# A change to a kernel

A Trainium2 kernel in raw Bass. Each change is traced through the code before it is run; then its result is given, and at the end why.

## The inputs

From the reference program:

~~~python
kernel_name = 'mk_flamingo_gated_d4_seqx_r8_97fbf6'
~~~

The reference program's inputs, by name, type and shape:

~~~text
x: float32 [2, 512, 128]
ctx_1024: float32 [2, 77, 128]
mask_1x1xSxS2_bk1: bool [1, 1, 512, 77]
mask_BxSx1_ik1: int32 [2, 512, 1]
g_xattn: float32 [4]
g_ffn: float32 [4]
L0_xattn_Wq: float32 [128, 128]
L0_xattn_Wk: float32 [128, 128]
L0_xattn_Wv: float32 [128, 128]
L0_xattn_Wp: float32 [128, 128]
L0_xattn_bp: float32 [128]
L0_xattn_lq1: float32 [4]
L0_xattn_lk1: float32 [4]
L0_xattn_lq2: float32 [4]
L0_xattn_lk2: float32 [4]
L0_xattn_subln_w: float32 [8]
L0_ffn_router_w: float32 [128, 8]
L0_ffn_w1: float32 [8, 128, 512]
L0_ffn_w2: float32 [8, 512, 128]
L1_xattn_Wq: float32 [128, 128]
L1_xattn_bq: float32 [128]
L1_xattn_Wk: float32 [128, 128]
L1_xattn_bk: float32 [128]
L1_xattn_Wv: float32 [128, 128]
L1_xattn_bv: float32 [128]
L1_xattn_Wo: float32 [128, 128]
L1_xattn_bo: float32 [128]
L1_ffn_W_r: float32 [128, 128]
L1_ffn_W_k: float32 [128, 128]
L1_ffn_W_v: float32 [128, 128]
L1_ffn_mu_r: float32 [128]
L1_ffn_mu_k: float32 [128]
L2_xattn_Wq: float32 [128, 128]
L2_xattn_bq: float32 [128]
L2_xattn_Wk: float32 [128, 128]
L2_xattn_bk: float32 [128]
L2_xattn_Wv: float32 [128, 128]
L2_xattn_bv: float32 [128]
L2_xattn_Wo: float32 [128, 128]
L2_xattn_bo: float32 [128]
L2_ffn_router_w: float32 [8, 128]
L2_ffn_router_bias: float32 [8]
L2_ffn_sw1: float32 [128, 256]
L2_ffn_sw3: float32 [128, 256]
L2_ffn_sw2: float32 [256, 128]
L2_ffn_ew1: float32 [8, 128, 128]
L2_ffn_ew2: float32 [8, 128, 128]
L3_xattn_Wq: float32 [128, 128]
L3_xattn_bq: float32 [128]
L3_xattn_Wk: float32 [128, 128]
L3_xattn_bk: float32 [128]
L3_xattn_Wv: float32 [128, 128]
L3_xattn_bv: float32 [128]
L3_xattn_Wo: float32 [128, 128]
L3_xattn_bo: float32 [128]
L3_ffn_mosa_router_w: float32 [128, 8]
L3_ffn_mosa_wqkv: float32 [128, 8, 192]
L3_ffn_mosa_wo: float32 [512, 128]
L3_ffn_dense_wqkv: float32 [128, 8, 192]
L3_ffn_dense_wo: float32 [512, 128]
~~~

## The kernel

This version passes the check below. Parts that the changes do not touch are left out, as marked.

~~~python
from contextlib import ExitStack
import numpy as np
import concourse.bass as bass
from concourse import mybir
F32 = mybir.dt.float32
I32 = mybir.dt.int32
U8 = mybir.dt.uint8
ALU = mybir.AluOpType
ACT = mybir.ActivationFunctionType
AX = mybir.AxisListType
D = 128
B = 2
T = 512
N = B * T
NT = N // 128
TB = T // 128
SK = 77
# ... lines 18 to 20 left out
EPS = 1e-5
# ... lines 22 to 24 left out
ATTN = [dict(layer=0, nsub=4, nh=8, qd=32, mrow=32, scale=0.5),
        dict(layer=2, nsub=2, nh=8, qd=64, mrow=64, scale=8 ** -0.5),
        dict(layer=3, nsub=2, nh=4, qd=64, mrow=64, scale=128 ** -0.5)]
for _c in ATTN:
    _c["rows"] = _c["nh"] * SK
# ... lines 30 to 36 left out
HP = 64
# ... lines 38 to 41 left out
for _b in range(B):
    SPARSE += [(_b, s) for s in ("gather", "angles", "turn0", "swapped", "qk", "v", "turn1", "scores", "turn2",
                                 "weights", "turn3", "sums", "out0", "out1")]
# ... lines 45 to 47 left out
def slot(u, j):
    n = 3 * (u - FIRST_SPARSE) + j
    return SLOTS[n] if 0 <= n < len(SLOTS) else (0, None)
def signals(c):
    units = B * c["nsub"]
    parts = units * len(c["chunks"])
    first = B if c["layer"] == 0 else 0
# ... lines 55 to 62 stand in the diff
def columns(*widths):
    at, out = 0, {}
    for name, w in widths:
        out[name] = (at, at + w)
        at += w
    out["_"] = at
    return out
CONST = columns(("ident", 128), ("center", 128), ("tri", 128), ("ones", 128), ("mean", 1),
                ("head8", 16), ("head8mean", 16), ("block8", 128), ("firstw", 64), ("slot0", 64),
# ... lines 72 to 78 left out
def constants():
    c = np.zeros((128, CONST["_"]), np.float32)
# ... lines 81 to 84 left out
    put("ident", np.eye(128))
# ... lines 86 to 90 left out
    put("head8mean", (p[:, None] // 8 == np.arange(16)) / 8.0)
# ... lines 92 to 105 left out
    d = np.zeros((128, CONST3["_"]), np.float32)
# ... lines 107 to 120 left out
    def minus(nh, copies):
        m = np.zeros((nh, copies, nh, SK), np.float32)
        for h in range(nh):
            m[h, :, h] = -1.0
        return m.reshape(nh, -1)
    return {"const": c, "const3": d,
            "minus0": minus(8, 8), "minus1": minus(8, 4), "minus2": minus(4, 4)}
def build(nc, A, out):
    with ExitStack() as ctx:
# ... lines 130 to 136 left out
        PS = ctx.enter_context(nc.psum_tensor("PS", [128, 8, 512], F32))
        cst = sb("cst", [128, CONST["_"]])
        cst3 = sb("cst3", [128, CONST3["_"]])
        cols = sb("cols", [128, COLS["_"]])
        rows = sb("rows", [1, ROWS["_"]])
# ... lines 142 to 164 left out
        def C(name, p=128):
            lo, hi = CONST[name]
            return cst[0:p, lo:hi]
# ... lines 168 to 176 left out
        ident = C("ident")
        sq = sb("sq", [128, B, T])
# ... lines 179 to 185 left out
        small = sb("small", [128, 16])
# ... lines 187 to 193 left out
        va8 = sb("va8", [128, B, 2, 5, 72])
        VA = [va8, va8, sb("va16", [128, B, 2, 3, 68])]
        PTB = sb("PTB", [128, 8, T])
        QA = PTB[:].rearrange("p (b s) t -> p b s t", b=B)
        mx = sb("mx", [128, B, 4, TB, 8])
        PT = sb("PT", [128, 4, T])
        OT = sb("OT", [128, B, 2, T])
# ... lines 201 to 207 stand in the diff
        rmsr = sb("rmsr", [128, B, TB, 16])
        yb = sb("yb", [128, B, T])
        keep = wmoe[:, E * F:E * F + 5 * T].rearrange("p (c t) -> p c t", c=5)
        mbias = sb("mbias", [128, TB, SK])
# ... lines 212 to 218 stand in the diff
        eo = sb("eo", [128, 2, 128])
        destb = sq[:].rearrange("p b t -> p (b t)")
        gateb = xc[:].rearrange("p b t -> p (b t)")
        kf = sb("kf", [SK, B, 128])
        vs = sb("vs", [SK, B, 128])
        kvm = sb("kvm", [128, B, 128])
        ksh = sb("ksh", [128, B, 16])
        rt = sb("rt", [128, 10, 64])
        QK = [wmoe[:, 0:4 * T].rearrange("p (j t) -> p j t", j=4),
              wmoe[:, 4 * T:8 * T].rearrange("p (j t) -> p j t", j=4), PTB[:, 4:8]]
        AVT = wmoe[:, 8 * T:16 * T].rearrange("p (b n t) -> p b n t", b=B, n=4)
        GT = [sq[:, 0, :], sq[:, 1, :], xc[:, 0, :], xc[:, 1, :]]
        xg = att[:, 0, :]
        sqk = OT[0:64, 0]
        spv = OT[0:64, 1]
        spp = att[0:64, 1, :]
# ... lines 235 to 257 left out
        lot = {name: n for n, group in enumerate(loads) for name, _ in group}
        @block.sync
        def _(sp):
            for n, group in enumerate(loads):
# ... lines 262 to 265 left out
                for name, dst in group:
                    if name == "minus0":
                        sp.wait_ge(S("pool_set"), 1)
                    shape, src = dst.shape, A[name]
# ... lines 270 to 273 left out
                    sp.dma_start(dst, src).then_inc(S(f"loaded_{n}"), 16)
# ... lines 275 to 281 left out
        class Chain:
            def __init__(self, eng, name):
                self.eng, self.name, self.n = eng, name, 0
            def __call__(self, ins):
                self.n += 1
                ins.then_inc(S(self.name), 1)
# ... lines 288 to 290 left out
        def _(pe):
            def mm(o, l, r, start=True, stop=True):
                return nc.tensor.matmul(o, l, r, start=start, stop=stop, skip_group_check=True)
            def ln_centre(i, b):
# ... lines 295 to 298 left out
                mm(PS[:, centre_bank(i, b), :], C("center"), xb[b]).then_inc(S("ln_centered"), 1)
# ... lines 300 to 304 left out
            def ln_spread(i, b):
                pe.wait_ge(S("ln_rstd"), 2 * i + b + 1)
                for t in range(TB):
                    last = nc.tensor.transpose(PS[:, 2 * b + 1, t * 128:(t + 1) * 128],
                                               rstd[:, b, t:t + 1].to_broadcast([128, 128]), ident)
# ... lines 310 to 314 left out
            def context(a, w, vbias):
                c = ATTN[a]
                nsub, qd, chunks = c["nsub"], c["qd"], c["chunks"]
                s_ = lambda n: S("at_" + n)
                arrived(pe, *(["ctx", "wa0"] if a == 0 else [f"wa{c['layer']}"]))
                for s in range(nsub):
# ... lines 321 to 332 left out
            def attention(a, i, w):
                c = ATTN[a]
                nsub, nh, qd, mr = c["nsub"], c["nh"], c["qd"], c["mrow"]
# ... lines 336 to 341 left out
                for b in range(B):
# ... lines 343 to 345 left out
                    else:
                        if b == 1:
                            pe.wait_ge(s_("v_placed"), before(a, "v_placed") + 2)
                        for s in range(nsub):
                            mm(PS[0:qd, 4 + 2 * b + s, :], w[:, 0, s * qd:(s + 1) * qd], h[b]).then_inc(s_("query"), 1)
                units = [(b, s) for b in range(B) for s in range(nsub)]
# ... lines 352 to 354 left out
                def scores(u):
                    b, s = units[u]
                    if s == 0:
                        pe.wait_ge(s_("k_built"), before(a, "k_built") + nsub * (b + 1))
                        pe.wait_ge(s_("q_placed"), before(a, "q_placed") + nsub * (b + 1))
# ... lines 360 to 367 left out
                def maxima(u):
                    b, s = units[u]
                    pe.wait_ge(s_("max_taken"), before(a, "max_taken") + TB * (u + 1))
                    if u == 0:
                        pe.wait_ge(s_("q_placed"), before(a, "q_placed") + nsub * B)
                    for name, n in cleared(u):
                        pe.wait_ge(s_(name), before(a, name) + n)
                    for t in range(TB):
                        last = nc.tensor.transpose(PS[0:nh, 7, t * 128:(t + 1) * 128], mx[:, b, s, t, 0:nh], ident)
                    last.then_inc(s_("max_rows"), 1)
# ... lines 378 to 385 stand in the diff
                    pe.wait_ge(s_("max_placed"), before(a, "max_placed") + u + 1)
                    def pv(j):
                        g = u * nc_ + j
                        m = chunks[j][1]
# ... lines 390 to 397 stand in the diff
                        if g >= 2:
                            pe.wait_ge(s_("probs"), before(a, "probs") + g - 1)
                        mm(PS[0:m, 4 + g % 2, :], KA[a][:, b, s, c0:c0 + m],
                           QA[:, b, s, :]).then_inc(s_("shifted"), 1)
                        if j >= 1:
                            pv(j - 1)
                        if j == 2 and u + 1 < len(units):
                            maxima(u + 1)
                        elif j >= 1:
                            step()
# ... lines 408 to 462 stand in the diff
                    if todo:
                        todo.pop(0)()
                scores(0)
                maxima(0)
                for u in range(len(units)):
                    if u + 1 < len(units):
                        scores(u + 1)
                    unit[0] = u + 1
                    weigh(u)
# ... lines 472 to 480 stand in the diff
                pe.wait_ge(s_("y_placed"), before(a, "y_placed") + B)
            def moe():
                arrived(pe, "rw0")
                for b in range(B):
                    if b == 0:
                        ln_centre(1, 1)
# ... lines 487 to 490 left out
                    for t in range(TB):
                        n = b * TB + t
                        nc.tensor.transpose(PS[:, 4 + b, t * 128:(t + 1) * 128], h[b][:, t * 128:(t + 1) * 128], ident)
# ... lines 494 to 499 left out
                mm(PS[:, 7, 0:64], C("tri"), rt[:, 3, :], stop=False)
                mm(PS[:, 7, 0:64], C("ones"), rt[:, 4, :], start=False).then_inc(S("moe_cum"), 1)
                for t in range(NT):
                    pe.wait_ge(S("moe_G"), t + 1)
                    for k in range(2):
                        last = mm(PS[:, k, :], htok[:, t, :], G[:, t % 2, k * 512:(k + 1) * 512],
# ... lines 506 to 510 left out
                for t in range(NT):
                    last = nc.tensor.transpose(PS[:, 4 + t // 4, (t % 4) * 128:(t % 4) * 128 + 128],
                                               r8t[:, 5, t:t + 1].to_broadcast([128, 128]), ident)
                last.then_inc(S("moe_slots"), 1)
                for t in range(NT):
                    last = nc.tensor.transpose(PS[:, 6 + t // 4, (t % 4) * 128:(t % 4) * 128 + 128],
                                               r8t[:, 6, t:t + 1].to_broadcast([128, 128]), ident)
# ... lines 518 to 537 left out
                def combine(e):
                    pe.wait_ge(S("moe_eo"), e + 1)
                    pe.wait_ge(S("moe_GT"), e + 1)
                    for k in range(2):
                        last = mm(PS[:, 2 + k, :], eo[:, e % 2, :], G[:, e % 2, k * 512:(k + 1) * 512],
                                  start=(e == 0), stop=(e == E - 1))
                    last.then_inc(S("moe_combined"), 1)
# ... lines 545 to 552 left out
            def linear():
# ... lines 554 to 581 left out
                for b in range(B):
                    pe.wait_ge(S("lin_att"), b + 1)
                    mm(PS[:, 6 + b, :], wa1[:, 3, :], att[:, b, :]).then_inc(S("lin_proj"), 1)
            def rwkv():
                layernorm(3)
                arrived(pe, "wf1")
                for b in range(B):
# ... lines 589 to 591 left out
                    mm(PS[:, 5 + 2 * b, :], wf1[:, 1, :], sq[:, b, :]).then_inc(S("mix_up"), 1)
                for b in range(B):
                    pe.wait_ge(S("mix_k2"), b + 1)
                    mm(PS[:, 2 * b, :], wf1[:, 2, :], att[:, b, :]).then_inc(S("mix_v"), 1)
            def experts():
                arrived(pe, "sw13", "sw2", "ew1", "ew2")
                def ups(n):
# ... lines 599 to 605 left out
                    else:
                        e = j - 2
                        mm(PS[:, 2 + n % 2, :], ew1[:, e, :], h[b]).then_inc(S("ex_up"), 1)
                        for t in range(TB):
                            at = (b * TB + t) * 8 + e
# ... lines 611 to 637 left out
            def final_layer():
# ... lines 639 to 683 left out
                def weigh(u, k):
# ... lines 685 to 690 left out
                    at = hd // 2 * 192 + hd % 2 * 64
                    mm(PS[:, 6, k * 128:512], VD[b * TB + k][:, at:at + 128], PTB[:, g % 4, k * 128:512],
                       start=(k == 0), stop=(k == 3)).then_inc(S("d_weighed"), 1)
                def dens(p):
                    if p == NU // 2 - 1:
                        pe.wait_ge(S("d_den"), NU)
                    for t in range(TB):
                        last = mm(PS[:, 0, 2 * t:2 * t + 2], dend[:, p % 2, t * 128:(t + 1) * 128], ident[:, 0:128:64])
                    last.then_inc(S("d_dens"), 1)
                def spread(p):
                    pe.wait_ge(S("d_wide"), p + 1)
                    for t in range(TB):
                        last = nc.tensor.transpose(PS[:, 1, t * 128:(t + 1) * 128], wide[:, t * 128:(t + 1) * 128], ident)
                    last.then_inc(S("d_spread"), 1)
                def sparse(b, s):
# ... lines 706 to 711 left out
                    heads = [slice(hd * 64, hd * 64 + 64) for hd in range(8)]
# ... lines 713 to 796 left out
                for u in range(NU):
# ... lines 798 to 814 left out
                    if z == 1 and r > 0:
                        dens(r - 1)
# ... lines 817 to 821 left out
                    if z == 1 and r > 0:
                        spread(r - 1)
                    sparse(*slot(u, 2))
                pe.wait_ge(S("d_normed"), NU // 2 - 1)
                dens(NU // 2 - 1)
                spread(NU // 2 - 1)
# ... lines 828 to 837 left out
        def _(act):
            A_ = nc.scalar.activation
            def ln_squares(i, b):
                act.wait_ge(S("ln_centered"), 2 * i + b + 1)
                A_(sq[:, b, :], PS[:, centre_bank(i, b), :], ACT.Square).then_inc(S("ln_act"), 1)
# ... lines 843 to 846 left out
            def context(a, kbias, kfunc, obias):
                c = ATTN[a]
                nsub, qd = c["nsub"], c["qd"]
                s_ = lambda n: S("at_" + n)
                act.wait_ge(s_("keys"), before(a, "keys") + 1)
                if a > 0:
                    act.wait_ge(s_("k_built"), before(a, "k_built"))
                    A_(small[:, 11 + a:12 + a], PS[:, KBANK[a], 400:401], ACT.Identity, bias=V(obias))
                for s in range(nsub):
                    src = PS[0:qd, KBANK[a] + s // 2, (s % 2) * 154:(s % 2) * 154 + 154]
                    dst = kT[0:qd, s, :]
                    if a > 0:
                        last = A_(dst, src, kfunc, bias=V(kbias, qd, s))
                    else:
                        last = nc.scalar.copy(dst, src)
                last.then_inc(s_("k_placed"), 1)
            def attention(a, i, qbias):
                c = ATTN[a]
                nsub, nh, qd, mr = c["nsub"], c["nh"], c["qd"], c["mrow"]
# ... lines 866 to 870 left out
                for b in range(B):
                    for s in range(nsub):
# ... lines 873 to 876 left out
                        else:
                            act.wait_ge(s_("query"), before(a, "query") + nsub * b + s + 1)
                            A_(QA[0:qd, b, s, :], PS[0:qd, 4 + 2 * b + s, :], ACT.Identity,
                               bias=V(qbias, qd, s)).then_inc(s_("q_placed"), 1)
                units = [(b, s) for b in range(B) for s in range(nsub)]
                chunks = c["chunks"]
                def place(u):
# ... lines 884 to 892 stand in the diff
                        A_(rmsr[:, b, :, :], rms[:, b, :].rearrange("p (t n) -> p t n", t=TB),
                           ACT.Sqrt).then_inc(s_("rms_r"), 1)
                def project(b):
                    act.wait_ge(s_("projected"), before(a, "projected") + b + 1)
                    A_(yb[:, b, :], PS[:, 7, :], ACT.Identity,
                       bias=V("bp") if a == 0 else small[:, 11 + a:12 + a]).then_inc(s_("y_placed"), 1)
                todo = []
                def step():
                    if todo:
                        todo.pop(0)()
                nothing = lambda: None
                place(0)
                for u, (b, s) in enumerate(units):
                    for j, (c0, m) in enumerate(chunks):
# ... lines 907 to 910 left out
                        A_(PT[0:m, g % 4, :], PS[0:m, 4 + g % 2, :], ACT.Exp,
                           scale=c["scale"]).then_inc(s_("probs"), 1)
                        if j == 2 and u + 1 < len(units):
                            place(u + 1)
                        elif j >= 1:
                            step()
                    if len(chunks) == 3:
# ... lines 918 to 927 stand in the diff
            def moe():
                ln_squares(1, 1)
                for b in range(B):
                    act.wait_ge(S("moe_logits"), b + 1)
                    nc.scalar.copy(htok[:, b * TB:(b + 1) * TB, :],
                                   PS[:, 4 + b, :].rearrange("p (t f) -> p t f", t=TB)).then_inc(S("moe_htok"), 1)
                act.wait_ge(S("moe_diff"), 1)
                A_(rt[:, 2, :], rt[:, 1, :], ACT.Exp).then_inc(S("moe_exp"), 1)
# ... lines 936 to 943 left out
                for e in range(E):
# ... lines 945 to 947 left out
                    A_(hid[:, e % 2, :], PS[:, 4 + e % 2, :], ACT.Gelu_apprx_tanh).then_inc(S("moe_gelu"), 1)
            def linear():
# ... lines 950 to 953 left out
                for b in range(B):
                    act.wait_ge(S("lin_proj"), b + 1)
                    act.wait_ge(S("lin_att"), b + 1)
                    A_(yb[:, b, :], PS[:, 6 + b, :], ACT.Identity, bias=V("bo1")).then_inc(S("lin_y"), 1)
            def rwkv():
                layernorm(3)
                for b in range(B):
                    act.wait_ge(S("mix_up"), 2 * b + 1)
                    A_(yb[:, b, :], PS[:, 4 + 2 * b, :], ACT.Sigmoid).then_inc(S("mix_act"), 1)
                    act.wait_ge(S("mix_up"), 2 * b + 2)
                    A_(PTB[:, b, :], PS[:, 5 + 2 * b, :], ACT.Relu).then_inc(S("mix_act"), 1)
            def experts():
                ln_squares(5, 1)
                act.wait_ge(S("ex_logits"), 1)
                A_(rt[:, 0, :], PS[:, 6, 0:64], ACT.Sigmoid).then_inc(S("ex_sig"), 1)
                for n in range(20):
# ... lines 970 to 972 left out
                    A_(PTB[:, 4 + n % 4, :], PS[:, 2 + n % 2, :],
                       ACT.Silu if n < 4 else ACT.Gelu).then_inc(S("ex_act"), 1)
            def final_layer():
# ... lines 976 to 982 left out
                def router(b):
# ... lines 984 to 986 left out
                    nc.scalar.copy(htok[:, b * TB:(b + 1) * TB, :],
# ... lines 988 to 997 left out
                def sparse(b, s):
# ... lines 999 to 1007 left out
                    elif s == "swapped":
                        act.wait_ge(S("sp_product"), made(b, s))
                        A_(sps[:, 0, :], PS[64:128, 7, 0:8], ACT.Exp, scale=-1.0).then_inc(S("sp_gate"), 1)
                    elif s == "scores":
                        act.wait_ge(S("sp_diff"), b + 1)
                        A_(spp, sdiff, ACT.Exp, scale=HP ** -0.5).then_inc(S("sp_p"), 1)
# ... lines 1014 to 1028 left out
                for u in range(NU):
                    r, z = divmod(u, 2)
                    for k in range(4):
# ... lines 1032 to 1035 left out
                        A_(PTB[:, g % 4, k * 128:512], PS[:, 4 + g % 2, k * 128:512], ACT.Exp,
                           scale=HP ** -0.5).then_inc(S("d_probs"), 1)
# ... lines 1038 to 1054 left out
            A_(tg[:], V("g"), ACT.Tanh).then_inc(S("gates"), 1)
            act.wait_ge(S("lam_dots"), 2)
            A_(small[:, 2:4], small[:, 0:2], ACT.Exp).then_inc(S("gates"), 1)
# ... lines 1058 to 1066 left out
        def _(dve):
            link = Chain(dve, "dve_own")
            v = nc.vector
            def ln_eps(i, b):
                dve.wait_ge(S("ln_var"), 2 * i + b + 1)
                v.tensor_scalar(veps[:, b, :], PS[:, 2 * b + 1, 0:TB], EPS, None, ALU.add).then_inc(S("ln_veps"), 1)
# ... lines 1073 to 1081 left out
            def widen(dst, src, width):
                n = src.shape[2]
                return v.tensor_copy(dst.rearrange("p (t n w) -> p t n w", t=TB, n=n),
                                     src.unsqueeze(3).to_broadcast([128, TB, n, width]))
# ... lines 1086 to 1088 left out
            def context(a):
                c = ATTN[a]
                nh, chunks = c["nh"], c["chunks"]
                s_ = lambda n: S("at_" + n)
                vm = C("vmask8" if nh == 8 else "vmask16").rearrange("p (c f) -> p c f", f=64)
                full = [j for j, (_, m) in enumerate(chunks) if m == 128]
                for b in range(B):
                    dve.wait_ge(s_("values"), before(a, "values") + b + 1)
                    for z in range(2):
                        n = len(full)
                        v.tensor_tensor(VA[a][:, b, z, 0:n, 0:64],
# ... lines 1100 to 1102 left out
                        at = (n % 4) * 128 + z * 64
                        last = v.tensor_tensor(VA[a][0:m, b, z, n, 0:64], PS[0:m, VBANK[a][b] + n // 4, at:at + 64], vm[0:m, n, :],
                                               ALU.mult)
                    last.then_inc(s_("v_placed"), 1)
            def attention(a, i, layer):
                c = ATTN[a]
                nsub, nh, qd = c["nsub"], c["nh"], c["qd"]
# ... lines 1110 to 1114 left out
                units = [(b, s) for b in range(B) for s in range(nsub)]
                def maxima(u):
                    b, s = units[u]
                    for t in range(TB):
# ... lines 1119 to 1122 left out
                        if a == 1:
                            dst = sm[:, n % 2, :].rearrange("p (j h k) -> p j h k", j=2, k=SK)
                            for j in range(2):
                                ins = v.tensor_tensor(dst[:, j], src[:, j],
                                                      mbias[:, t, :].unsqueeze(1).to_broadcast([128, 4, SK]), ALU.add)
                            link(ins)
                            src = dst
                        v.tensor_reduce(mx[:, b, s, t, 0:nh].rearrange("p (j h) -> p j h", h=4), src, AX.X, ALU.max).then_inc(s_("max_taken"), 1)
                def take(u):
                    b, s = units[u]
                    for j, (c0, m) in enumerate(chunks):
                        if a == 1:
                            g = u * len(chunks) + j
                            dve.wait_ge(s_("probs"), before(a, "probs") + g + 1)
                            v.scalar_tensor_tensor(PT[0:m, g % 4, :], PT[0:m, g % 4, :], BIG, keep[0:m, j, :],
                                                   ALU.min, ALU.mult).then_inc(s_("p_masked"), 1)
                        if j >= 1 and not (j == 2 and u + 1 < len(units)):
                            step()
                    if len(chunks) == 3:
# ... lines 1142 to 1182 stand in the diff
                        link(v.tensor_tensor(yb[:, b, :], yb[:, b, :], mask3f[:, b * T:(b + 1) * T], ALU.mult))
                    residual(b, layer)
                todo = []
                def step():
                    if todo:
                        todo.pop(0)()
                maxima(0)
                for u, (b, s) in enumerate(units):
                    if u + 1 < len(units):
                        maxima(u + 1)
# ... lines 1193 to 1206 stand in the diff
            def first_max(vals, out_, tmp, m):
                v3 = lambda t: t.rearrange("p (t e) -> p t e", e=8)
                link(v.tensor_reduce(m, v3(vals), AX.X, ALU.max))
                link(v.tensor_tensor(v3(tmp), v3(vals), m.unsqueeze(2).to_broadcast([128, 8, 8]), ALU.is_equal))
                link(v.tensor_tensor(tmp, tmp, C("firstw"), ALU.mult))
                link(v.tensor_reduce(m, v3(tmp), AX.X, ALU.max))
                link(v.tensor_tensor(v3(out_), v3(tmp), m.unsqueeze(2).to_broadcast([128, 8, 8]), ALU.is_equal))
            v3 = lambda t: t.rearrange("p (t e) -> p t e", e=8)
            def moe():
# ... lines 1216 to 1219 left out
                link(v.tensor_reduce(r8t[:, 0, :], v3(rt[:, 0, :]), AX.X, ALU.max))
                v.tensor_tensor(v3(rt[:, 1, :]), v3(rt[:, 0, :]), r8t[:, 0, :].unsqueeze(2).to_broadcast([128, 8, 8]),
# ... lines 1222 to 1224 left out
                for t in range(1, NT):
                    ins = v.tensor_tensor(rt[:, 4, t * 8:t * 8 + 8], rt[:, 4, t * 8 - 8:t * 8], rt[:, 3, t * 8 - 8:t * 8],
                                          ALU.add)
                    if t < NT - 1:
                        link(ins)
                ins.then_inc(S("moe_prefix"), 1)
                dve.wait_ge(S("moe_exp"), 1)
                link(v.tensor_reduce(r8t[:, 7, :], v3(rt[:, 2, :]), AX.X, ALU.add))
                link(v.reciprocal(r8t[:, 6, :], r8t[:, 7, :]))
                dve.wait_ge(S("moe_cum"), 1)
                link(v.tensor_tensor(rt[:, 6, :], PS[:, 7, 0:64], rt[:, 3, :], ALU.mult))
                link(v.tensor_reduce(r8t[:, 2, :], v3(rt[:, 6, :]), AX.X, ALU.add))
                link(v.tensor_tensor(rt[:, 7, :], C("slot0"), rt[:, 3, :], ALU.mult))
                link(v.tensor_reduce(r8t[:, 3, :], v3(rt[:, 7, :]), AX.X, ALU.add))
# ... lines 1239 to 1254 left out
                for e in range(E):
                    if e >= 2:
                        dve.wait_ge(S("moe_combined"), e - 1)
                    v.tensor_scalar(G[:, e % 2, :], destb[:], C("slotid")[:, e:e + 1], None,
# ... lines 1259 to 1265 left out
            def linear():
# ... lines 1267 to 1273 left out
                v.tensor_tensor(kvm[:], PS[:, 5, 0:256].rearrange("p (b f) -> p b f", b=B),
                                C("block8").unsqueeze(1).to_broadcast([128, B, 128]), ALU.mult)
                v.tensor_tensor(ksh[:], PS[:, 5, 256:288].rearrange("p (b f) -> p b f", b=B),
                                C("head8").unsqueeze(1).to_broadcast([128, B, 16]), ALU.mult).then_inc(S("lin_kvm"), 1)
# ... lines 1278 to 1281 left out
                for b in range(B):
# ... lines 1283 to 1285 left out
                    widen(xc[:, b, :], rmsr[:, b, :, :], 8).then_inc(S("lin_rec"), 1)
                for b in range(B):
                    dve.wait_ge(S("lin_bcast"), b + 1)
                    dve.wait_ge(S("lin_numc"), b + 1)
                    v.tensor_tensor(att[:, b, :], yb[:, b, :], PS[:, 2 * b + 1, :], ALU.mult).then_inc(S("lin_att"), 1)
# ... lines 1291 to 1293 left out
            def rwkv():
# ... lines 1295 to 1301 left out
                for b in range(B):
                    dve.wait_ge(S("mix_act"), 2 * b + 2)
                    v.tensor_tensor(att[:, b, :], PTB[:, b, :], PTB[:, b, :], ALU.mult).then_inc(S("mix_k2"), 1)
# ... lines 1305 to 1342 left out
            def final_layer():
# ... lines 1344 to 1351 left out
                def maxima(u):
# ... lines 1353 to 1355 left out
                    for t in range(TB):
                        ins = v.tensor_reduce(mxd[:, u % 2, t:t + 1], PS[:, t, (3 - t) * 128:512], AX.X, ALU.max)
                    ins.then_inc(S("d_max"), 1)
                def diagonal(u, k):
# ... lines 1360 to 1362 left out
                    v.scalar_tensor_tensor(blk, blk, BIG, C("tri"), ALU.min, ALU.mult).then_inc(S("d_masked"), 1)
# ... lines 1364 to 1368 left out
                def recip(p):
                    dve.wait_ge(S("d_dens"), p + 1)
                    link(v.reciprocal(recd[:], PS[:, 0, 0:2 * TB].rearrange("p (t n) -> p t n", n=2)))
                    widen(wide, recd[:], 64).then_inc(S("d_wide"), 1)
# ... lines 1373 to 1381 left out
                def one_hots(b):
                    for t in range(TB):
                        at = t * 16 + b * 8
# ... lines 1385 to 1389 left out
                def sparse(b, s):
                    def product():
                        dve.wait_ge(S("sp_product"), made(b, s))
                    if s == "columns":
# ... lines 1394 to 1398 left out
                        for t in range(1, TB):
                            ins = v.tensor_tensor(selT[:, 1, t * 16:t * 16 + 16], selT[:, 1, t * 16 - 16:t * 16],
# ... lines 1401 to 1403 left out
                        ins.then_inc(S("sp_taken"), 1)
# ... lines 1405 to 1414 left out
                    elif s == "swapped":
                        product()
                        for j in range(2):
                            ins = v.tensor_tensor(trig[:, 2 + j, :], PS[32 * j:32 * j + 32, 7, :], trig[:, 1, :], ALU.mult)
                        ins.then_inc(S("sp_taken"), 1)
# ... lines 1420 to 1443 left out
                    elif s in ("out0", "out1"):
                        a = int(s[-1])
                        product()
                        for z in range(2):
                            ins = v.tensor_tensor(
# ... lines 1449 to 1452 left out
                        ins.then_inc(S("sp_taken"), 1)
# ... lines 1454 to 1462 left out
                first = QK[0][0:32, 0:4:2, :]
# ... lines 1464 to 1466 left out
                v.tensor_tensor(first, first, den4[:, 0:4:2, :], ALU.add).then_inc(S("d_first"), 1)
# ... lines 1468 to 1499 left out
            v.tensor_reduce(small[:, 0:1], small[:, 8:12], AX.X, ALU.add).then_inc(S("lam_dots"), 1)
            dve.wait_ge(S("lam_dots"), 1)
            link(v.tensor_tensor(small[:, 8:12], V("lq2"), V("lk2"), ALU.mult))
            v.tensor_reduce(small[:, 1:2], small[:, 8:12], AX.X, ALU.add).then_inc(S("lam_dots"), 1)
# ... lines 1504 to 1521 left out
        def _(pool):
# ... lines 1523 to 1527 left out
            def zero_queries(a):
# ... lines 1529 to 1531 left out
                g.memset(QA if a == 0 else QA[c["mrow"]:128, :, 0:c["nsub"]], 0.0).then_inc(S("at_q_zeroed"), 1)
                pool.wait_ge(S("at_q_zeroed"), a + 1)
            def build(a, b):
# ... lines 1535 to 1539 left out
                for s in range(c["nsub"]):
                    g.tensor_tensor(KA[a][0:qd, b, s, :].rearrange("p (n k) -> p n k", k=SK),
                                    kT[0:qd, s, b * SK:(b + 1) * SK].unsqueeze(1).to_broadcast([qd, c["nh"], SK]),
                                    km.unsqueeze(2).to_broadcast([qd, c["nh"], SK]), ALU.mult).then_inc(S("at_k_built"), 1)
# ... lines 1544 to 1675 left out
~~~

## The check

Each version is built for the chip and then run in the instruction-level simulator with its race detector on. The run must end, and the outputs must be finite and agree with the reference within bounds. A version can fail by a data race, a semaphore race, a deadlock, NaN or inf, wrong values, a read of memory that it has not written, or a refusal by the build. The simulator fills memory that was never written with NaN and refuses most reads of bytes that still belong to an earlier tile.

## Change 1, to the kernel above

~~~diff
--- before.py
+++ after.py
@@ -55,8 +55,7 @@
     return dict(q_zeroed=1, keys=1, k_placed=1, values=B, v_placed=B, query=B if c["layer"] == 0 else units, q_placed=units,
                 k_built=units, scores=units * TB, max_taken=units * TB, max_rows=units, max_placed=units,
                 shifted=parts, probs=parts, weighed=parts, p_masked=parts if c["layer"] == 2 else 0, o_taken=units,
-                dens=B, recs=B, rec_bcast=B * c["nsub"] // 2, normed=first, att_raw=first, att_sq=first, rms_ms=first, rms_eps=first, rms_r=first,
-                rms_wide=first, rms_bcast=first, att_done=B, projected=B, y_placed=B)
+                rms_eps=first, rms_r=first, rms_done=first, turned=B, att_done=B, projected=B, y_placed=B)
 POOL_SET = dict(ones=11, iota=12, keep=14, mask3=15, slots=19, last=24)
 def before(a, name):
     return sum(signals(c)[name] for c in ATTN[:a])
@@ -201,7 +200,6 @@
         G = OT[:].rearrange("p b z t -> p b (z t)")
         qf = OT[:, 0]
         den4 = sb("den4", [32, 4, T])
-        den = den4[0:8]
         rec = sb("rec", [128, B, TB, 32])
         att = sb("att", [128, B, T])
         rms = sb("rms", [128, B, 64])
@@ -212,7 +210,6 @@
         sm = wmoe[:, 0:4 * 308].rearrange("p (n k) -> p n k", n=2)
         pool_iota = sb("pool_iota", [128, 1024])
         htok = sb("htok", [128, NT, 128])
-        wider = htok[:].rearrange("p (z t) f -> p z (t f)", z=2)
         r8t = sb("r8t", [128, 10, 8])
         ein = PT[:, 2:4].rearrange("p a t -> p (a t)")
         hid = PT[:, 0:2]
@@ -378,8 +375,7 @@
                 def cleared(u):
                     if u in (0, 1) or u <= nsub:
                         return []
-                    return {(0, 5): [("recs", 1)], (0, 6): [("rms_eps", 1)], (0, 7): [("rms_eps", 1)],
-                            (1, 3): [("recs", 1)], (2, 3): [("recs", 1)]}[a, u]
+                    return {(0, 7): [("y_placed", 1)], (1, 3): [("att_done", 1)], (2, 3): [("att_done", 1)]}.get((a, u), [])
                 def weigh(u):
                     b, s = units[u]
                     nc_ = len(chunks)
@@ -390,8 +386,10 @@
                         pe.wait_ge(s_("p_masked" if a == 1 else "probs"), before(a, "p_masked" if a == 1 else "probs") + g + 1)
                         if j == 0 and u > 0:
                             pe.wait_ge(s_("o_taken"), before(a, "o_taken") + u)
-                        last = mm(PS[0:64 + nh, 6, :], VA[a][0:m, b, s % 2, j, :], PT[0:m, g % 4, :],
-                                  start=(j == 0), stop=(j == nc_ - 1))
+                        w_ = 64 + nh
+                        for t in range(TB):
+                            last = mm(PS[:, 6, t * w_:(t + 1) * w_], PT[0:m, g % 4, t * 128:(t + 1) * 128],
+                                      VA[a][0:m, b, s % 2, j, :], start=(j == 0 and t == 0), stop=(j == nc_ - 1))
                         last.then_inc(s_("weighed"), 1)
                     for j, (c0, m) in enumerate(chunks):
                         g = u * nc_ + j
@@ -408,55 +406,27 @@
                     pv(nc_ - 1)
                     if nc_ == 3:
                         step()
-                def dens(b):
+                def placed(b):
+                    return min(unit[0] + 1, len(units))
+                def turn(b):
+                    if a == 0:
+                        pe.wait_ge(s_("rms_done"), b + 1)
+                    pe.wait_ge(s_("o_taken"), before(a, "o_taken") + nsub * (b + 1))
+                    pe.wait_ge(s_("max_placed"), before(a, "max_placed") + placed(b))
                     if b == 1:
                         pe.wait_ge(s_("y_placed"), before(a, "y_placed") + 1)
-                    pe.wait_ge(s_("o_taken"), before(a, "o_taken") + nsub * (b + 1))
-                    pe.wait_ge(s_("max_placed"), before(a, "max_placed") + min(nsub * (b + 1) + 1, len(units)))
                     for t in range(TB):
-                        for s in range(nsub):
-                            at = t * 32 + s * nh
-                            last = nc.tensor.transpose(PS[:, 7, at:at + nh], den[0:nh, s, t * 128:(t + 1) * 128],
-                                                       ident[0:nh, 0:nh])
-                    last.then_inc(s_("dens"), 1)
-                def spread(b, z):
-                    if z == 0:
-                        pe.wait_ge(s_("recs"), before(a, "recs") + b + 1)
-                    else:
-                        pe.wait_ge(s_("normed"), before(a, "normed") + b + 1)
-                    if z == 0:
-                        pe.wait_ge(s_("max_placed"), before(a, "max_placed") + placed(b))
-                    for t in range(TB):
-                        last = nc.tensor.transpose(PS[:, 7, t * 128:(t + 1) * 128],
-                                                   wider[:, z, t * 128:(t + 1) * 128], ident)
-                    last.then_inc(s_("rec_bcast"), 1)
-                def placed(b):
-                    return min(unit[0] + 1, len(units))
-                def mean_squares(b):
-                    pe.wait_ge(s_("att_sq"), before(a, "att_sq") + b + 1)
-                    for t in range(TB):
-                        last = mm(PS[:, 7, t * 16:(t + 1) * 16], sq[:, b, t * 128:(t + 1) * 128], C("head8mean"))
-                    last.then_inc(s_("rms_ms"), 1)
-                def rms_spread(b):
-                    pe.wait_ge(s_("rms_wide"), before(a, "rms_wide") + b + 1)
-                    pe.wait_ge(s_("max_placed"), before(a, "max_placed") + placed(b))
-                    for t in range(TB):
-                        last = nc.tensor.transpose(PS[:, 7, t * 128:(t + 1) * 128],
-                                                   wider[:, 0, t * 128:(t + 1) * 128], ident)
-                    last.then_inc(s_("rms_bcast"), 1)
+                        last = nc.tensor.transpose(PS[:, 7, t * 128:(t + 1) * 128], OT[:, b, 0, t * 128:(t + 1) * 128],
+                                                   ident)
+                    last.then_inc(s_("turned"), 1)
                 def project(b):
                     pe.wait_ge(s_("att_done"), before(a, "att_done") + b + 1)
                     mm(PS[:, 7, :], w[:, 3, :], att[:, b, :]).then_inc(s_("projected"), 1)
                 def ending(b):
-                    yield lambda: dens(b)
-                    yield lambda: spread(b, 0)
-                    if a == 0:
-                        yield lambda: spread(b, 1)
-                        yield lambda: mean_squares(b)
-                        if b == 0:
-                            for _ in range(3):
-                                yield lambda: None
-                        yield lambda: rms_spread(b)
+                    if a == 0 and b == 0:
+                        for _ in range(4):
+                            yield lambda: None
+                    yield lambda: turn(b)
                     yield lambda: project(b)
                 todo, unit = [], [0]
                 def step():
@@ -472,9 +442,11 @@
                     if units[u][1] == nsub - 1:
                         todo += ending(units[u][0])
                 ln_centre(i + 1, 0)
-                step()
+                if a > 0:
+                    step()
                 ln_variance(i + 1, 0)
-                step()
+                if a > 0:
+                    step()
                 ln_spread(i + 1, 0)
                 while todo:
                     step()
@@ -884,9 +856,6 @@
                     b, s = units[u]
                     act.wait_ge(s_("max_rows"), before(a, "max_rows") + u + 1)
                     nc.scalar.copy(QA[mr:mr + nh, b, s, :], PS[0:nh, 7, :]).then_inc(s_("max_placed"), 1)
-                def square(b):
-                    act.wait_ge(s_("att_raw"), before(a, "att_raw") + b + 1)
-                    A_(sq[:, b, :], att[:, b, :], ACT.Square).then_inc(s_("att_sq"), 1)
                 def root(b):
                     if b == 1:
                         act.wait_ge(s_("rms_eps"), 2)
@@ -918,10 +887,10 @@
                         step()
                     if s == nsub - 1:
                         if a == 0:
-                            todo += [nothing, nothing, lambda b=b: square(b), lambda b=b: root(b)]
-                            todo += [nothing] * (4 if b == 0 else 1) + [lambda b=b: project(b)]
+                            todo += [nothing] * 5 if b == 0 else [lambda: root(1)]
                         else:
-                            todo += [nothing, nothing, lambda b=b: project(b)]
+                            todo += [nothing]
+                        todo += [lambda b=b: project(b)]
                 ln_squares(i + 1, 0)
                 while todo:
                     step()
@@ -1142,41 +1111,38 @@
                         step()
                     dve.wait_ge(s_("weighed"), before(a, "weighed") + len(chunks) * (u + 1))
                     z = s % 2
-                    v.tensor_copy(OT[64 * z:64 * z + 64, b, s // 2, :], PS[0:64, 6, :])
-                    v.tensor_copy(den[0:nh, s, :], PS[64:64 + nh, 6, :]).then_inc(s_("o_taken"), 1)
-                def reciprocals(b):
-                    dve.wait_ge(s_("dens"), before(a, "dens") + b + 1)
-                    link(v.reciprocal(rec[:, b, :, 0:nsub * nh],
-                                      PS[:, 7, 0:128].rearrange("p (t n) -> p t n", t=TB)[:, :, 0:nsub * nh]))
-                    for z in range(nsub // 2):
-                        ins = widen(wider[:, z, :], rec[:, b, :, 2 * z * nh:2 * (z + 1) * nh], 64 // nh)
-                    ins.then_inc(s_("recs"), 1)
-                def normalise(b):
-                    dve.wait_ge(s_("rec_bcast"), before(a, "rec_bcast") + nsub // 2 * b + 1)
+                    o = PS[:, 6, 0:TB * (64 + nh)].rearrange("p (t n) -> p t n", t=TB)
+                    heads = lambda t: t.rearrange("p t (n f) -> p t n f", n=nh)
+                    link(v.reciprocal(rec[:, b, :, 0:nh], o[:, :, 64:64 + nh]))
+                    share = rec[:, b, :, 0:nh].unsqueeze(3).to_broadcast([128, TB, nh, 64 // nh])
+                    dst = OT[:, b, 0, :].rearrange("p (t f) -> p t f", t=TB)[:, :, 64 * z:64 * z + 64]
+                    if s < 2:
+                        v.tensor_tensor(heads(dst), heads(o[:, :, 0:64]), share, ALU.mult).then_inc(s_("o_taken"), 1)
+                    else:
+                        second = OT[:, b, 1, 0:TB * 64].rearrange("p (t f) -> p t f", t=TB)
+                        link(v.tensor_tensor(heads(second), heads(o[:, :, 0:64]), share, ALU.mult))
+                        v.scalar_tensor_tensor(dst, second, small[:, 4:5], dst, ALU.mult, ALU.add).then_inc(s_("o_taken"), 1)
+                def mean_squares(b):
+                    dve.wait_ge(s_("o_taken"), nsub * (b + 1))
+                    link(v.tensor_tensor(OT[:, b, 1, :], OT[:, b, 0, :], OT[:, b, 0, :], ALU.mult))
+                    link(v.tensor_reduce(rms[:, b, :], OT[:, b, 1, :].rearrange("p (n f) -> p n f", f=8), AX.X, ALU.add))
+                    ins = v.tensor_scalar(rms[:, b, :], rms[:, b, :], 1.0 / 8.0, EPS, ALU.mult, ALU.add)
+                    if b == 1:
+                        link(ins)
+                        ins = v.reciprocal(rms[:, b, :], rms[:, b, :])
+                    ins.then_inc(s_("rms_eps"), 1)
+                def scale(b):
+                    dve.wait_ge(s_("rms_r"), b + 1)
+                    sums = OT[:, b, 0, :].rearrange("p (n f) -> p n f", f=8)
+                    v.tensor_tensor(sums, sums, rmsr[:, b, :, :].rearrange("p t n -> p (t n)").unsqueeze(2)
+                                    .to_broadcast([128, 64, 8]), ALU.mult).then_inc(s_("rms_done"), 1)
+                def place(b):
+                    dve.wait_ge(s_("turned"), before(a, "turned") + b + 1)
                     if a == 0:
-                        v.tensor_tensor(OT[:, b, 0, :], OT[:, b, 0, :], PS[:, 7, :], ALU.mult).then_inc(s_("normed"), 1)
-                        dve.wait_ge(s_("normed"), before(a, "normed") + b + 1)
+                        ins = v.tensor_scalar(att[:, b, :], PS[:, 7, :], small[:, 5:6], None, ALU.mult)
                     else:
-                        v.tensor_tensor(att[:, b, :], OT[:, b, 0, :], PS[:, 7, :], ALU.mult).then_inc(s_("att_done"), 1)
-                def combine(b):
-                    dve.wait_ge(s_("rec_bcast"), before(a, "rec_bcast") + 2 * b + 2)
-                    link(v.tensor_tensor(OT[:, b, 1, :], OT[:, b, 1, :], PS[:, 7, :], ALU.mult))
-                    v.scalar_tensor_tensor(att[:, b, :], OT[:, b, 1, :], small[:, 4:5], OT[:, b, 0, :],
-                                           ALU.mult, ALU.add).then_inc(s_("att_raw"), 1)
-                def root(b):
-                    dve.wait_ge(s_("rms_ms"), before(a, "rms_ms") + b + 1)
-                    if b == 0:
-                        v.tensor_scalar(rms[:, b, :], PS[:, 7, 0:64], EPS, None, ALU.add).then_inc(s_("rms_eps"), 1)
-                    else:
-                        link(v.tensor_scalar(rms[:, b, :], PS[:, 7, 0:64], EPS, None, ALU.add))
-                        v.reciprocal(rms[:, b, :], rms[:, b, :]).then_inc(s_("rms_eps"), 1)
-                def repeat(b):
-                    dve.wait_ge(s_("rms_r"), before(a, "rms_r") + b + 1)
-                    widen(wider[:, 0, :], rmsr[:, b, :, :], 8).then_inc(s_("rms_wide"), 1)
-                def scale(b):
-                    dve.wait_ge(s_("rms_bcast"), before(a, "rms_bcast") + b + 1)
-                    v.scalar_tensor_tensor(att[:, b, :], att[:, b, :], small[:, 5:6], PS[:, 7, :], ALU.mult,
-                                           ALU.mult).then_inc(s_("att_done"), 1)
+                        ins = v.tensor_copy(att[:, b, :], PS[:, 7, :])
+                    ins.then_inc(s_("att_done"), 1)
                 def add(b):
                     dve.wait_ge(s_("y_placed"), before(a, "y_placed") + b + 1)
                     if a == 2:
@@ -1193,14 +1159,15 @@
                     take(u)
                     if s == nsub - 1:
                         if a == 0:
-                            idle = [lambda b: None] * 2 if b == 0 else []
-                            todo += [lambda f=f, b=b: f(b) for f in
-                                     [reciprocals, normalise, combine, root] + idle + [repeat, scale, add]]
-                        else:
-                            todo += [lambda f=f, b=b: f(b) for f in (reciprocals, normalise, add)]
-                step()
+                            mean_squares(b)
+                            todo += [lambda: None] * 3 if b == 0 else []
+                            todo += [lambda b=b: scale(b)]
+                        todo += [lambda b=b: place(b), lambda b=b: add(b)]
+                if a > 0:
+                    step()
                 ln_eps(i + 1, 0)
-                step()
+                if a > 0:
+                    step()
                 ln_scale(i + 1, 0)
                 while todo:
                     step()
~~~

### Trace

1. Hunks in order.
- `signals`: drops `dens`, `recs`, `rec_bcast`, `normed`, `att_raw`, `att_sq`, `rms_ms`, `rms_wide`, `rms_bcast`; adds `rms_done`, `turned`.
- Buffers: aliases `den` and `wider` go.
- PE `cleared`: new table for the bank 7 gate of `maxima`.
- PE `pv`: four matmuls per chunk, token-major, into bank 6, all 128 partitions.
- PE `dens`, `spread`, `mean_squares`, `rms_spread` go; `turn` (bank 7) comes; `ending` is rescheduled.
- PE tail: two `step()` calls only for `a > 0`.
- ACT: `square` goes; `todo` changes.
- DVE `take`: divides out of bank 6 into `OT`, using `rec`; new `mean_squares`, `scale`, `place`.
- DVE loop and tail: new schedule.

2. Bank 6 flags. `start=(j == 0 and t == 0)` is true once per unit. The Trainium skill's PSUM page states that the first such matmul clears the bits of the whole bank on the written quadrants, and that a later matmul without the flag overwrites where the bit is clear. With nh=8, `w_` is 72 and t=0..3 covers columns 0..287; with nh=4, 68 and 0..271. Both fit 512 columns. At j=0, t=1..3 find clear bits and overwrite; at j=1 all four add. The regions are disjoint columns of one output partition range, so the accumulation holds.

3. Operand shapes of `pv`. The stationary operand is `PT[0:m, g % 4, t*128:(t+1)*128]`, m by 128; the moving operand is `VA[a][0:m, b, s % 2, j, :]`, m by 72 or 68. The output is 128 tokens by 72 or 68. The partitions of both operands start at 0. `weighed` is still incremented once per chunk, on the t=3 matmul, and matmuls complete in program order, so it covers all four.

4. DVE `take`. `link(v.reciprocal(rec[:, b, :, 0:nh], o[:, :, 64:64 + nh]))` precedes the multiply. The multiply has one PSUM input, `o`, and one SBUF input, `share`. Its dims are [128, 4, 8, 8] (nh=8) or [128, 4, 4, 16] (nh=4). Could unit u+1's reciprocal overwrite `rec` while unit u's multiply still reads it? PE's unit u+1 waits `o_taken` at `before + u + 1` before j=0, and DVE waits for that unit's `weighed`. The order is closed.

5. Units with s of 2 and 3 (a=0 only). `second` is written under `link`, then `scalar_tensor_tensor(dst, second, small[:, 4:5], dst, ...)` adds to the half that s-2 wrote. That earlier write incremented `o_taken`, which the later `weighed` implies. The writer of `small[:, 4:5]` is in left-out lines, so its time is not judged.

6. RMS for a=0. `OT[:, b, 0, :]` viewed as 64 groups of 8 gives n = t*16 + feature//8, matching `rms`, 64 wide, and `rmsr`, TB by 16. `1.0 / 8.0` and `EPS` give the mean square plus epsilon. For b=1, `reciprocal` follows `link(ins)` and ACT's `root(1)` takes the square root. For b=0, no printed ACT call makes `rms_r`; the printed `A_(rmsr...` is indented under `if b == 1:`, so ACT never made it for b=0 before either. The maker is in left-out lines.

7. Bank 7 schedule for a=0, 8 units, taking five chunks (616 rows at 128). `ending(0)` is queued after `weigh(3)`: four idles, turn, project. `weigh(4)` steps at j=1,3,4: three idles. `weigh(5)`: j=1 the fourth idle; j=2 `maxima(6)`; j=3 `turn(0)`; j=4 `project(0)`. In `weigh(5)`, `unit[0]` is 6, so `placed` is 7. ACT's seventh `max_placed` is `place(6)`, which needs `max_rows` 7, already issued by `maxima(6)`. Then `weigh(6)` j=2 issues `maxima(7)`, gated on `y_placed` 1. DVE runs three idles in `take(4)`, then scale, place, add in `take(5)`. ACT has five idles, then project at the third step of its u=5 trip. These meet.

8. a=0, batch 1. After `weigh(7)`, `turn(1)` waits `rms_done` 2, `o_taken` 8, `max_placed` min(9, 8) = 8 and `y_placed` 1. ACT runs `ln_squares` then `root(1)`; DVE runs `ln_eps`, `ln_scale`, then scale, place, add. PE issues the layer-norm pieces before `turn(1)`, as the two skipped `step()` calls imply. No cycle appears in the printed lines.

9. Bank 7 schedule for a=1: nsub=2, 4 units, no idles on PE. After `weigh(1)`, `todo += ending(0)` gives [turn(0), project(0)]. The loop then sets `unit[0] = u + 1`, that is 3, and runs `weigh(2)`. At j=1, `j == 2` is false, so `elif j >= 1: step()` calls `turn(0)`. Which count does it ask for? `placed(b)` returns `min(unit[0] + 1, len(units))` = min(4, 4) = 4, so PE waits `max_placed >= before + 4`, with `before` equal to 8: 12.

10. Who supplies the fourth a=1 increment? ACT's `place(3)`, issued at j=2 of its u=2 trip, after `act.wait_ge(s_("max_rows"), before(a, "max_rows") + u + 1)` with u=3, so `max_rows` 12. That comes only from `last.then_inc(s_("max_rows"), 1)` in `maxima(3)`. PE calls `maxima(u + 1)` with u=2 at j=2 of `weigh(2)`, after the j=1 step in its own queue. PE is therefore parked in `turn(0)` on a value that needs an instruction behind it.

11. Could anything else lift the semaphore? `max_placed` is incremented only by `place` among the printed lines, once per unit: 8 in a=0, then place(0), place(1), place(2), giving 11. The removed `dens(b)` asked for `min(nsub * (b + 1) + 1, len(units))` = 3 at this same j=1 position, and in a=1 only the later `spread` used `placed`, after `maxima(3)`. Moreover the new `cleared` entry (1, 3) makes `maxima(3)` wait `att_done` 1, which needs `turned` from `turn(0)`; turn is meant to precede `maxima(3)`, yet waits for its consequence. The cycle is closed in both directions.

12. a=2: 4 units, three chunks; `weigh(1)` ends with `step()` while its todo is still empty, since `ending(0)` is appended afterwards. `weigh(2)` j=1 again runs `turn(0)` with count 4 before `maxima(3)`. It would have the same cycle, though a=1 is met first.

13. Weighing. The token-major matmuls, normalisation and a=0 schedule hold in what is printed. The a=1 wait is unsatisfiable on every schedule, since it follows PE's program order alone. The forecast is that the first attention layer gets through and PE then stops for ever in `turn(0)` of the second, a deadlock.

Verdict before the run: it deadlocks (chance of passing: 4 in 100).

### Result

The version deadlocked.

~~~text
DeadlockException: Deadlock detected!
simulate(): machine quiescent with 51 timeline(s) still parked — deadlock:
  core 0 I-1115: parked on SemWait { wait: SyncWait { sync_type: semaphore, id: 129, ant_name: Some("at_max_placed"), wait_mode: sem_ge_imm, wait_value: Some(12), wait_reg: None }, receive_overhead_ns: 29 }
  core 0 I-2814: parked on SemWait { wait: SyncWait { sync_type: semaphore, id: 130, ant_name: Some("at_shifted"), wait_mode: sem_ge_imm, wait_value: Some(53), wait_reg: None }, receive_overhead_ns: 4 }
  core 0 I-3880: parked on SemWait { wait: SyncWait { sync_type: semaphore, id: 135, ant_name: Some("at_turned"), wait_mode: sem_ge_imm, wait_value: Some(3), wait_reg: None }, receive_overhead_ns: 7 }
[cut]
~~~

## Trying a fix

Steps 9 to 11 found it: I-1115 is `turn(0)` waiting `at_max_placed` for 12 before `maxima(3)`; 53 and 3 are waits behind it. `placed` must count maxima already issued, also for step 12. `project(0)`, now directly after `maxima(3)`, needs that count before overwriting bank 7.

~~~diff
--- before.py
+++ after.py
@@ -373,4 +373,5 @@
                         last = nc.tensor.transpose(PS[0:nh, 7, t * 128:(t + 1) * 128], mx[:, b, s, t, 0:nh], ident)
                     last.then_inc(s_("max_rows"), 1)
+                    unit[0] = u + 1
                 def cleared(u):
                     if u in (0, 1) or u <= nsub:
@@ -408,5 +409,5 @@
                         step()
                 def placed(b):
-                    return min(unit[0] + 1, len(units))
+                    return unit[0]
                 def turn(b):
                     if a == 0:
@@ -422,4 +423,5 @@
                 def project(b):
                     pe.wait_ge(s_("att_done"), before(a, "att_done") + b + 1)
+                    pe.wait_ge(s_("max_placed"), before(a, "max_placed") + placed(b))
                     mm(PS[:, 7, :], w[:, 3, :], att[:, b, :]).then_inc(s_("projected"), 1)
                 def ending(b):
@@ -438,5 +440,4 @@
                     if u + 1 < len(units):
                         scores(u + 1)
-                    unit[0] = u + 1
                     weigh(u)
                     if units[u][1] == nsub - 1:
~~~

In a=1 and a=2 `turn(0)` now asks for 3 local placements, already reachable, and `project(0)` for 4, which `place(3)` supplies without waiting for `projected`. In a=0 `turn(0)` still asks for 7. The order `turn`, `place`, `maxima(3)`, `place(3)`, `project` closes. Left are a fault in unseen lines or in later layers that the stop hid, and an unseen reader of `unit`, which is unlikely. Chance of passing: 85 in 100.

The patched version passed the check.

The pass confirms that PE now gets through both later attention layers, in each of which the code puts `turn(0)` ahead of `maxima(3)`; the patched version was not run on a chip. This cures the fault and keeps the whole change. In those layers the new wait holds `project(0)` only until ACT's `place(3)` has read bank 7, which `project(0)` then overwrites. The new wait in `project` was not tested alone, so its need rests on the code. Nothing else printed needs mending.

## Why change 1 failed

A wait in an in-order queue can be met only if whatever supplies its last increment does not itself need an instruction behind that wait. The printed code gives this rule. Before the change `dens(0)` kept it by asking for `nsub * (b + 1) + 1`. `spread`, later in the queue, used `placed` and so also kept bank 7 for ACT's copy before `project` wrote there.

A chip would hang too: the code makes the wait unsatisfiable in PE's own queue, and the Trainium skill's page on debugging hangs names unsatisfiable semaphore waits as a cause.

The trace in hindsight. The forecast was right, and steps 9 to 11 decided it. The message fits the five chunks that step 7 took, whose construction is left out. It also shows that layer a=0 did not deadlock, as steps 7 and 8 argued. Steps 5 and 6 left the makers of `small[:, 4:5]` and batch 0's `rms_r` to unseen lines. Step 12's cycle in a=2 was not reached by the failing run; the patched version removes it by the same count. The trace did not examine `project(0)` after `maxima(3)` on bank 7. Once `turn(0)` asks for only 3 local placements, `project(0)` without its own `max_placed` wait could overwrite rows that ACT had not yet copied, a hazard that no run showed; the patched version adds the wait.

To carry over. When work moves earlier in an in-order queue, recompute each semaphore target at its new trip and confirm that whatever supplies the last increment needs no instruction behind the wait. A removed step's wait may also have protected a later write to the same PSUM bank.
